# A change to a kernel

A Trainium2 kernel in raw Bass. Each change is traced through the code before it is run; then its result is given, and at the end why.

## The inputs

From the reference program:

~~~python
kernel_name = 'mk_early_fusion_d1_tok_img1024_r4_052d98'
~~~

The reference program's inputs, by name, type and shape:

~~~text
x: float32 [64, 3, 96, 96]
txt: float32 [64, 77, 256]
L0_tok_pixel_masks: float32 [4, 1, 168, 168]
L0_tok_conv_w: float32 [256, 3, 14, 14]
L0_tok_class_emb: float32 [256]
L0_tok_la_ln_q_g: float32 [256]
L0_tok_la_ln_q_b: float32 [256]
L0_tok_la_wq: float32 [256, 256]
L0_tok_la_ln_kv_g: float32 [256]
L0_tok_la_ln_kv_b: float32 [256]
L0_tok_la_wkv: float32 [256, 512]
L0_tok_la_proj_w: float32 [256, 256]
L0_tok_la_proj_b: float32 [256]
L0_tok_ga_ln_q_g: float32 [256]
L0_tok_ga_ln_q_b: float32 [256]
L0_tok_ga_wq: float32 [256, 256]
L0_tok_ga_ln_kv_g: float32 [256]
L0_tok_ga_ln_kv_b: float32 [256]
L0_tok_ga_wkv: float32 [256, 512]
L0_tok_ga_proj_w: float32 [256, 256]
L0_tok_ga_proj_b: float32 [256]
L0_tok_mod_w: float32 [256, 256]
L0_tok_mod_b: float32 [256]
L0_attn_ln_g: float32 [256]
L0_attn_ln_b: float32 [256]
L0_attn_w_qkv: float32 [256, 768]
L0_attn_b_qkv: float32 [768]
L0_attn_w_rel: float32 [16, 16]
L0_attn_w_out: float32 [256, 256]
L0_attn_b_out: float32 [256]
L0_ffn_expert_weights: float32 [2048, 2]
L0_ffn_expert_indices: int32 [2048, 2]
L0_ffn_w1_A: float32 [512, 256]
L0_ffn_w1_B: float32 [512, 1024]
L0_ffn_w2_A: float32 [512, 1024]
L0_ffn_w2_B: float32 [512, 256]
~~~

## The kernel

This version passes the check below. Parts that the changes do not touch are left out, as marked.

~~~python
from contextlib import ExitStack
import math
import numpy as np
import concourse.bass as bass
from concourse import mybir
F32, I32, U16 = mybir.dt.float32, mybir.dt.int32, mybir.dt.uint16
ALU = mybir.AluOpType
ACT = mybir.ActivationFunctionType
X = mybir.AxisListType.X
NB, CIN, IMG = 64, 3, 96
C = 256
PS, CS, WIN = 14, 3, 2
# ... lines 13 to 19 left out
NE, RANK, FF, TOPK = 8, 64, 1024, 2
NTOK = 2048
NTILE = 39
NSLOT = 48
# ... lines 24 to 37 left out
def row(ap, parts):
    return ap.rearrange("(a n) -> a n", a=1).to_broadcast([parts, ap.shape[0]])
def tokenizer_block(nc, ctx, S, I, R, A, L, big, pout, cout, ident_all, banks):
    NN = NTOK // 128 * TOPK
# ... lines 42 to 59 left out
    def sb(name, shape, dt=F32):
        return ctx.enter_context(nc.sbuf_tensor(name, shape, dt))
    wqkv, cols, mhalf = A["wqkv"], A["cols"], A["mhalf"]
    addri, entry = R["addri"], R["entry"]
    slots = R["list"].rearrange("p j -> (p j)").rearrange("(n a) -> n a", a=1)
# ... lines 65 to 68 left out
    kv_half = [A["qk"][:].rearrange("p k n -> p (k n)")[:, 0:NW * 2 * C].rearrange("p (n c) -> p n c", c=2 * C), L["kv"]]
    kv = kv_half[0]
    cwT = sb("cwT", [PCH, 5, C])
    red = sb("red", [128, 2, C])
    wq = sb("wq", [128, 2, C]); wkv = sb("wkv", [128, 2, 2 * C])
    gwq = sb("gwq", [128, 2, C])
    early = sb("early", [128, 4 * 4 * T])
    shiftb = early[:, 0:1024].rearrange("p (k c n) -> p k c n", k=4, c=2)
    bq_row = early[:, 1024:1024 + C]
    gbq_row = sb("gbq_row", [128, C])
    pj_row = sb("pj_row", [128, C]); gpj_row = sb("gpj_row", [HB, C])
    cls = sb("cls", [128, C])
    gq = sb("gq", [128, C]); wg1 = sb("wg1", [128, 2, C]); wgs0 = sb("wgs0", [128, 2, H8])
    PS8 = [banks[:, k, :] for k in range(8)]
    upper = sb("upper", [128, 128]); ones = sb("r_ones", [128, 128]); steps = sb("steps", [128, NSLOT + NN])
    keep = sb("keep", [128, NE, NN])
    ei = sb("ei", [128, NN], I32); ef = sb("ef", [128, NN]); ec = sb("ec", [128, NN]); ew = sb("ew", [128, NN])
    ok = sb("ok", [128, NN])
    hit, total, upto, rank, more = (kv[:, k, 0:NE * NN].rearrange("p (e n) -> p e n", e=NE) for k in range(5))
    ntile = sb("ntile", [128, NE]); tend = sb("tend", [128, NE]); base = sb("base", [128, NE]); one8 = sb("one8", [128, NE])
    past = sb("past", [128, NSLOT, NE]); tef = sb("tef", [128, NSLOT])
    pos = sb("pos", [128, NN]); posi = R["slot_of"]
    ti = sb("ti", [128, NN], I32); pi = sb("pi", [128, NN], I32); tf = sb("tf", [128, NN]); pf = sb("pf", [128, NN])
    addr = sb("addr", [128, NN])
    fused = R["fused"].rearrange("(b t) c -> b t c", t=T)
    def gain(k, c):
        return cols[:, 4 * k + c:4 * k + c + 1]
    def shift(k):
        return cols[:, 4 * k + 2:4 * k + 4]
    def stat_of(item):
        kind, h, k = item
        return {"kv": 10 * h + 1 + k, "q": 10 * h, "lg": 20 + h, "gq": 22}[kind]
    def token_room(n):
        return PS8[(4, 5, 2)[n]][:, 0:256]
    def quarter_room(k):
        return PS8[(0, 1, 3, 6)[k]][:, 0:4 * T]
    def sync(sp):
        sp.dma_start(cwT[:], I["conv_rows"]).then_inc(S["conv_in"], 16)
        for k, (lo, hi) in enumerate(GROUPS):
            if k == 2:
                sp.dma_start(ei[:], I["ff_expert_indices"]).then_inc(S["r_in"], 16)
                sp.dma_start(ew[:], I["ff_expert_weights"]).then_inc(S["r_in"], 16)
                sp.dma_start(steps[:], I["steps"]).then_inc(S["r_in"], 16)
                sp.dma_start(upper[:], I["upper"]).then_inc(S["r_in"], 16)
                sp.dma_start(keep[:], I["keep"]).then_inc(S["r_in"], 16)
            if k == 3:
                sp.dma_start(ident_all[:], I["ident"]).then_inc(S["ident_in"], 16)
                sp.dma_start(cols[:], I["cols"]).then_inc(S["ident_in"], 16)
                sp.dma_start(cls[:], row(I["class_emb"], 128)).then_inc(S["ident_in"], 16)
                sp.dma_start(entry[:], I["entry"]).then_inc(S["r_entry"], 16)
                sp.dma_start(R["list"], I["unfilled"]).then_inc(S["r_entry"], 16)
            if k == 4:
                sp.dma_start(wq[:], I["la_wq"].rearrange("(c p) n -> p c n", p=128)).then_inc(S["law_in"], 16)
                sp.dma_start(wkv[:], I["la_wkv"].rearrange("(c p) n -> p c n", p=128)).then_inc(S["law_in"], 16)
            sp.dma_start(patches[:, lo:hi, :, :], I["patches"][:, lo:hi, :, :]).then_inc(S["img_in%d" % k], 16)
        sp.dma_start(wqkv[:], I["at_w_qkv"].rearrange("(c p) n -> p c n", p=128)).then_inc(S["wqkv_in"], 16)
        sp.dma_start(gwq[:], I["ga_wq"].rearrange("(c p) n -> p c n", p=128)).then_inc(S["gaw_in"], 16)
        sp.dma_start(gwkv[:], I["ga_wkv"].rearrange("(c p) n -> p c n", p=128)).then_inc(S["gaw_in"], 16)
        for name, tile in (("la_proj_w", wpj), ("mod_w", wmod), ("ga_proj_w", gwpj)):
            sp.dma_start(tile[:], I[name].rearrange("(c p) n -> p c n", p=128)).then_inc(S["prw_in"], 16)
        sp.dma_start(pj_row[:], row(I["la_proj_b"], 128)).then_inc(S["prw_in"], 16)
        sp.dma_start(mod_row[:], row(I["mod_b"], 128)).then_inc(S["prw_in"], 16)
        sp.dma_start(gpj_row[:], row(I["ga_proj_b"], HB)).then_inc(S["prw_in"], 16)
        sp.dma_start(sel[:], I["sel"]).then_inc(S["prw_in"], 16)
        sp.dma_start(A["wout"][:], I["at_w_out"].rearrange("(c p) n -> p c n", p=128)).then_inc(S["a_w_in"], 16)
        sp.dma_start(A["out_row"][:], row(I["at_b_out"], 128)).then_inc(S["a_w_in"], 16)
# ... lines 135 to 143 stand in the diff
        sp.wait_ge(S["cout_ready"], 1)
        sp.dma_start(fused[0:HB, HW, :], cout[:, 0, :]).then_inc(S["tok_out0"], 16)
        sp.wait_ge(S["txt_in"], 16)
        sp.wait_ge(S["conv_done"], 18)
        sp.wait_ge(S["tok_out0"], 16 * 5)
        for k, (lo, hi) in enumerate(H_LOADS[:NFIRST]):
            sp.dma_start(H[:, lo:hi, :], R["fused"][128 * lo:128 * hi, :].rearrange("(n p) c -> p n c", p=128)).then_inc(S["h_in%d" % k], 16)
# ... lines 151 to 157 stand in the diff
            a, b = stat_of(first), stat_of(last) + 1
            pool.wait_ge(S["mv_ready"], mv_count[last])
            pool.tensor_scalar(rs[:, a:b], mv[:, a:b, 1], EPS, 1.0, ALU.add, ALU.mult).then_inc(S["vareps"], 1)
            pool.wait_ge(S["vareps"], n + 1)
            pool.tensor_tensor(rs[:, a:b], rs[:, a:b], mhalf[:, 0:b - a], ALU.pow).then_inc(S["rs_ready"], 1)
        def add_patch(h, k):
            pool.wait_ge(S["pe_ready"], 9 * h + k + 1)
            if k > 1:
                pool.wait_ge(S["red_sum"], 8 * h + k - 1)
            pool.tensor_tensor(red[:, h, :], pe[:, 0, :] if k == 1 else red[:, h, :], pe[:, k, :], ALU.add).then_inc(S["red_sum"], 1)
        def residual(h):
            pool.wait_ge(S["prw_in"], 16 * 7)
            pool.wait_ge(S["red_ready"], h + 1)
            pool.tensor_tensor(lout[:, h, :], red[:, h, :], pj_row[:], ALU.add).then_inc(S["res_row"], 1)
        def list_entries(lo, hi):
            for k in range(lo, hi):
                pool.indirect_dma_start(out=slots, out_offset=bass.IndirectOffsetOnAxis(addri[:, k:k + 1], 0),
                                        in_=entry[:, k:k + 1], in_offset=None).then_inc(S["r_listed"], 16)
        def three_rst(n):
            rst3 = A["rst6"][:, n:n + 3]
            pool.wait_ge(S["a_mv_ready"], n + 3)
            pool.tensor_scalar(rst3, A["mv6"][:, n:n + 3, 1], 1.0 + EPS, EPS * EPS, ALU.mult, ALU.add).then_inc(S["a_var"], 3)
            pool.wait_ge(S["a_var"], n + 3)
            pool.tensor_tensor(rst3, rst3, mhalf[:], ALU.pow).then_inc(S["a_rst"], 3)
        def prepare(n):
            pool.wait_ge(S["a_rst"], 6)
            pool.wait_ge(S["xT_done"], n - 2)
            pool.tensor_scalar(A["xh"][:, n % 3, :], H[:, n, :], A["mv6"][:, n, 0:1], A["rst6"][:, n:n + 1], ALU.subtract, ALU.mult).then_inc(S["xh_ready"], 1)
        rstd(0)
        for k in range(1, NW):
            add_patch(0, k)
            if k % 3 == 2:
                rstd(1 + k // 3)
        rstd(4)
        residual(0)
        pool.wait_ge(S["r_entry"], 32)
        pool.wait_ge(S["r_addr"], 1)
        list_entries(0, NFRONT)
        for k in range(1, NW):
            if k == 8:
                rstd(7)
            add_patch(1, k)
            if k == 2:
                rstd(5)
            if k == 5:
                rstd(6)
        rstd(8)
        rstd(9)
        residual(1)
        list_entries(NFRONT, NN)
        three_rst(0)
        three_rst(3)
        prepare(3)
        prepare(4)
        prepare(5)
    def tensor(te):
        def keep_busy(room, n):
            for _ in range(n):
                te.matmul(room[:, 0:128], ones[:], ones[:], start=True, stop=True)
        def conv(n):
            if n == 0:
                te.wait_ge(S["ones_set"], 1)
                keep_busy(PS8[0], 18)
                te.wait_ge(S["conv_in"], 16)
            for k, (lo, hi) in enumerate(GROUPS):
                if n == lo:
# ... lines 224 to 273 left out
        def turn_token(n):
# ... lines 275 to 282 left out
            for c in range(2):
                mm = te.transpose(token_room(n)[:, c * 128:c * 128 + 128], A["xh"][:, n % 3, c * 128:c * 128 + 128], ident_all[:])
# ... lines 285 to 411 left out
    def scalar(act):
# ... lines 413 to 479 left out
        for n in range(11, 22):
# ... lines 481 to 490 left out
            if n == 14:
                act.wait_ge(S["bias_read"], 1)
                act.activation(A["bvb"][:], cols[:, 24:26].unsqueeze(2).to_broadcast([128, 2, 128]), ACT.Copy).then_inc(S["bvb_ready"], 1)
# ... lines 494 to 506 left out
    def vector(v):
# ... lines 508 to 518 left out
        v.tensor_tensor(R["weight"][:], ok[:], ew[:], ALU.mult)
# ... lines 520 to 524 left out
        rchain(v.tensor_tensor_scan(upto.rearrange("p e n -> p (e n)"), keep[:].rearrange("p e n -> p (e n)"),
                                   total.rearrange("p e n -> p (e n)"), 0.0, ALU.mult, ALU.add))
        rchain(v.tensor_tensor(more, upto[:, :, NN - 1:NN].to_broadcast([128, NE, NN]),
                              steps[:, NSLOT:].unsqueeze(1).to_broadcast([128, NE, NN]), ALU.is_gt))
        rchain(v.tensor_reduce(ntile[:], more, X, ALU.add))
        rchain(v.tensor_tensor_scan(tend[:], one8[:], ntile[:], 0.0, ALU.mult, ALU.add))
        rchain(v.tensor_tensor(past[:], tend[:].unsqueeze(1).to_broadcast([128, NSLOT, NE]),
                              steps[:, 0:NSLOT].unsqueeze(2).to_broadcast([128, NSLOT, NE]), ALU.is_le))
        rchain(v.tensor_reduce(tef[:], past[:], X, ALU.add))
        rchain(v.tensor_scalar(tef[:], tef[:], float(NE - 1), None, ALU.min))
        rchain(v.tensor_copy(R["tile_expert"][:], tef[:]))
# ... lines 536 to 540 left out
        rchain(v.tensor_tensor(rank, rank, base[:].unsqueeze(2).to_broadcast([128, NE, NN]), ALU.add))
# ... lines 542 to 550 left out
        def chain(ins):
            chain.n += 1
            ins.then_inc(S["tk_step"], 1)
            v.wait_ge(S["tk_step"], chain.n)
        chain.n = 0
        def statistics(item, src):
            k = stat_of(item)
            chain(v.bn_stats(stats[:, k, :], src))
            v.bn_aggr(mv[:, k, :], stats[:, k, :]).then_inc(S["mv_ready"], 1)
        def patch_stats(n):
            v.wait_ge(S["pe_ready"], n + 1)
            statistics(("kv", n // 9, n % 9), pe[:, n % 9, :])
        def mean_patch(h):
            v.wait_ge(S["red_sum"], 8 * h + 8)
            v.tensor_scalar(red[:, h, :], red[:, h, :], 1.0 / NW, None, ALU.mult).then_inc(S["red_ready"], 1)
            v.wait_ge(S["red_ready"], h + 1)
            statistics(("q", h, 0), red[:, h, :])
        def normalise(n):
            kind, h, k = items[n]
            src = {"kv": pe[:, k, :], "q": red[:, h, :], "gq": cls[:], "lg": lout[:, h, :]}[kind]
            m = stat_of(items[n])
            v.wait_ge(S["rs_ready"], rs_count[items[n]])
            if n >= 2:
                v.wait_ge(S["xT_ps"], n - 1)
            v.tensor_scalar(xn[:, n % 2, :], src, mv[:, m, 0:1], rs[:, m:m + 1], ALU.subtract, ALU.mult).then_inc(S["xn_ready"], 1)
        def consume(n):
            kind, h, k = items[n]
            bank = PS8[6 + n % 2]
            v.wait_ge(S["proj_ps"], n + 1)
            if kind == "kv":
                v.tensor_tensor(kv_half[h][:, k, 0:C], bank[:, 0:C], bkv_row[:, 0:C], ALU.add).then_inc(S["proj_read"], 1)
            elif kind == "q":
                v.tensor_tensor(qv[:], bank[:, 0:C], bq_row, ALU.add).then_inc(S["proj_read"], 1)
            elif kind == "gq":
                v.tensor_tensor(gq[:], bank[:, 0:C], gbq_row[:], ALU.add).then_inc(S["proj_read"], 1)
            else:
                v.tensor_scalar(sg[:], bank[0:H8, C:C + 128], bs[:], None, ALU.add)
                v.tensor_tensor(gv[:], bank[:, 0:C], gbv_row[:], ALU.add).then_inc(S["proj_read"], 1)
            v.wait_ge(S["proj_read"], n + 1)
        def dots(h, k):
            part = kv_half[h]
            chain(v.tensor_tensor(part[:, k, 0:C], part[:, k, 0:C], qv[:], ALU.mult))
            chain(v.tensor_reduce(sc[:, k, :], part[:, k, 0:C].rearrange("p (h d) -> p h d", h=H8), X, ALU.add))
        def softmax_shift():
            chain(v.tensor_scalar(sc[:], sc[:], float(C) ** -0.5, None, ALU.mult))
            chain(v.tensor_reduce(sx[:], sc[:].rearrange("p n h -> p h n"), X, ALU.max))
            v.tensor_tensor(sc[:], sc[:], sx[:].unsqueeze(1).to_broadcast([128, NW, H8]), ALU.subtract).then_inc(S["sc_shifted"], 1)
        def softmax_divide(h):
            v.wait_ge(S["sc_exp"], h + 1)
            chain(v.tensor_reduce(ssum[:], sc[:].rearrange("p n h -> p h n"), X, ALU.add))
            chain(v.reciprocal(rsum[:], ssum[:]))
            chain(v.tensor_tensor(sc[:], sc[:], rsum[:].unsqueeze(1).to_broadcast([128, NW, H8]), ALU.mult))
        def weigh(h):
            v.wait_ge(S["v_read"], NW * (h + 1))
            vals = kv[:, :, C:2 * C].rearrange("p n (h d) -> p n h d", h=H8)
            chain(v.tensor_tensor(vals, vals, sc[:].unsqueeze(3).to_broadcast([128, NW, H8, DH8]), ALU.mult))
        def token_stats(n):
            v.wait_ge(S["h_in%d" % sum(n >= lo for lo, _ in H_LOADS[1:])], 16)
            v.bn_stats(A["stats"][:, n % 2, :], H[:, n, :]).then_inc(S["a_st"], 1)
            v.wait_ge(S["a_st"], n + 1)
            v.bn_aggr(A["mv6"][:, n, :], A["stats"][:, n % 2, :]).then_inc(S["a_mv_ready"], 1)
        def normal_stats(n):
            v.wait_ge(S["h_in%d" % sum(n >= lo for lo, _ in H_LOADS[1:])], 16)
            v.bn_stats(A["stats"][:, n % 2, :], H[:, n, :]).then_inc(S["a_st"], 1)
            v.wait_ge(S["a_st"], n + 1)
# ... lines 616 to 623 stand in the diff
            dst, scal, add, t = (A["qT"], A["ownq"], A["qadd"], k) if k < 2 else (A["kT"], A["own"], A["kadd"], k - 2)
            v.wait_ge(S["qk_done"], k + 1)
            v.wait_ge(S["kadd_half"], 1)
            v.wait_ge(S["a_step"], 3)
            for a in range(2):
                ins = v.scalar_tensor_tensor(out=dst[:, 0, a, t, :].rearrange("p (b t) -> p b t", b=4),
                                             in0=quarter_room(k).rearrange("p (b t) -> p b t", b=4),
                                             scalar=scal[:, a:a + 1], in1=add[:, a, t, :].unsqueeze(1).to_broadcast([128, 4, T]),
                                             op0=ALU.mult, op1=ALU.add)
            ins.then_inc(S["psQ_dve"], 1)
        def window_sum(h):
            vals = kv[:, :, C:2 * C]
            chain(v.tensor_tensor(vals[:, 0:4, :], vals[:, 0:4, :], vals[:, 4:8, :], ALU.add))
            chain(v.tensor_tensor(vals[:, 0:2, :], vals[:, 0:2, :], vals[:, 2:4, :], ALU.add))
            chain(v.tensor_tensor(vals[:, 0, :], vals[:, 0, :], vals[:, 1, :], ALU.add))
            chain(v.tensor_tensor(agg[:], vals[:, 0, :], vals[:, 8, :], ALU.add))
            v.tensor_tensor(agg[:], agg[:], bkv_row[:, C:2 * C], ALU.add).then_inc(S["agg_ready"], 1)
        def local_residual(h):
            v.wait_ge(S["tail_ps"], 7 * h + 2)
            v.wait_ge(S["res_row"], h + 1)
            v.tensor_tensor(lout[:, h, :], lout[:, h, :], PS8[5][:, 0:C], ALU.add).then_inc(S["lout_ready"], 1)
            v.wait_ge(S["lout_ready"], h + 1)
        def patch_row(h):
            v.wait_ge(S["tail_ps"], 7 * h + 4)
            v.tensor_tensor(pout[:, h, :], PS8[5][:, 0:C], mod_row[:], ALU.add).then_inc(S["pout_ready"], 1)
        def global_shift(h):
            s3 = sg[:].rearrange("p (w b) -> p w b", w=HW)
            chain(v.tensor_reduce(sgx[:], s3.rearrange("p w b -> p b w"), X, ALU.max))
            v.tensor_tensor(s3, s3, sgx[:].unsqueeze(1).to_broadcast([H8, HW, HB]), ALU.subtract).then_inc(S["sg_shifted"], 1)
        def global_divide(h):
            s3 = sg[:].rearrange("p (w b) -> p w b", w=HW)
            v.wait_ge(S["tail_act"], 4 * h + 3)
            chain(v.tensor_reduce(sgs[:], s3.rearrange("p w b -> p b w"), X, ALU.add))
            chain(v.reciprocal(sgr[:], sgs[:]))
            v.tensor_tensor(s3, s3, sgr[:].unsqueeze(1).to_broadcast([H8, HW, HB]), ALU.mult).then_inc(S["sg_ready"], 1)
        def global_weigh(h):
            v.wait_ge(S["tail_ps"], 7 * h + 5)
            g3 = gv[:].rearrange("p (h d) -> p h d", h=H8)
            v.tensor_tensor(g3, g3, PS8[4][:, 0:H8].unsqueeze(2).to_broadcast([128, H8, DH8]), ALU.mult).then_inc(S["prodg_ready"], 1)
        def class_row(h):
            v.wait_ge(S["tail_ps"], 7 * h + 7)
            v.tensor_tensor(cout[:, h, :], PS8[4][0:HB, 0:C], cls_row[:], ALU.add).then_inc(S["cout_ready"], 1)
        v.wait_ge(S["ident_in"], 48)
        statistics(("gq", 0, 0), cls[:])
        for k in range(4):
            v.tensor_copy(shiftb[:, k, :, :], shift(k).unsqueeze(2).to_broadcast([128, 2, 128])).then_inc(S["shiftb_ready"], 1)
        for n in range(9):
            patch_stats(n)
            if n == 6:
                v.wait_ge(S["shift_ps"], 1)
                v.tensor_copy(bq_row, PS8[4][:, 0:C]).then_inc(S["shift_rows"], 1)
                v.tensor_copy(bkv_row[:], PS8[5][:, :]).then_inc(S["shift_rows"], 1)
        v.wait_ge(S["shift_rows"], 2)
        normalise(0)
        normalise(1)
        mean_patch(0)
        for n in range(10):
            if n + 2 < 10:
                normalise(n + 2)
            consume(n)
            if n >= 3:
                dots(0, n - 3)
            if n == 8:
                v.wait_ge(S["shift_ps"], 2)
                v.tensor_copy(gbq_row[:], PS8[4][:, 0:C]).then_inc(S["shift_rows"], 1)
# ... lines 689 to 714 left out
        chain(v.tensor_tensor(wg1[:], gwkv[:, :, 0:C], gq[:].unsqueeze(1).to_broadcast([128, 2, C]), ALU.mult))
# ... lines 716 to 801 left out
def attention_space(sb):
    QT = 4 * T
    A = {"cols": sb("cols", [128, 26]), "wqkv": sb("wqkv", [128, 2, 3 * C]), "mhalf": sb("mhalf", [128, 3]),
# ... lines 805 to 810 left out
         "vs": sb("vs", [128, 3, NH, 32]), "xh": sb("xh", [128, 3, C]), "hT": sb("hT", [128, 2, 1024]), "qk": sb("qk_space", [128, 2, 8 * QT])}
# ... lines 812 to 815 left out
def attention_and_experts(nc, ctx, S, I, R, A, L, W, H, pc, ident_all, out, banks, old):
# ... lines 817 to 857 left out
    def sb(name, shape, dt=F32):
        return ctx.enter_context(nc.sbuf_tensor(name, shape, dt))
# ... lines 860 to 862 left out
    stats, mv, rst, xh, hT, qT, kT = A["stats"], A["mv"], A["rst"], A["xh"], A["hT"], A["qT"], A["kT"]
# ... lines 864 to 871 left out
    NX, NN = NTOK // 128, NTOK // 128 * TOPK
# ... lines 873 to 877 left out
    fused = R["fused"].rearrange("(b t) c -> b t c", t=T)
    NF, U = FF // 128, 4
    NPAIR = (NTILE + 1) // 2
# ... lines 881 to 888 left out
    planes = yv.rearrange("p r c -> p (r c)").bitcast(U16).rearrange("p (r k n) -> p r k n", r=4, k=4)
    fx_words = fx[:].rearrange("p r c -> p (r c)").bitcast(U16).rearrange("p (r k n l) -> p r k n l", r=2, k=2, l=2)
    turned_first, turned_next = (a[:, 0:4 * C].bitcast(U16).rearrange("p (r h k t) -> p r h k t", r=2, h=2, k=4)
                                 for a in (yv.rearrange("p r c -> p (r c)"), A["vs"][:].rearrange("p r h e -> p (r h e)")))
    pair_words = pair_xT.rearrange("p r h c t -> p (r h c t)").bitcast(U16).rearrange("p (r h c t l) -> p r h c t l", r=2, h=2, c=2, l=2)
# ... lines 894 to 906 left out
    texp = R["tile_expert"]
# ... lines 908 to 911 left out
    def halves(p):
        return [h for h in range(2) if 2 * p + h < NTILE]
# ... lines 914 to 917 left out
    def sync(sp):
        def load_tokens(k):
# ... lines 920 to 922 left out
            sp.dma_start(H[:, lo:hi, :], R["fused"][128 * lo:128 * hi, :].rearrange("(n p) c -> p n c", p=128)).then_inc(S["h_late%d" % (k % 2)], 16)
        def load(b):
# ... lines 925 to 936 left out
            if b % 2 == 1 and 25 <= b < 25 + 2 * NE:
                e = (b - 25) // 2
                sp.dma_start(W["WA"][:, e, :], I["wa"][:, e, :]).then_inc(S["f_w_in"], 16)
                sp.dma_start(W["WB"][:, e, :], I["wb"][:, e, :]).then_inc(S["f_w_in"], 16)
        def turn_pair(p):
# ... lines 942 to 950 left out
            for h in halves(p):
                j = 2 * p + h
                sp.dma_start_transpose(xT_planes(p)[:, h, :, :], R["slot_rows"][128 * j:128 * j + 128, :]).then_inc(S["pair_turned%d" % (p % 2)], 16)
# ... lines 954 to 961 left out
        def send_shares(m):
# ... lines 963 to 965 left out
            sp.dma_start(R["shares"].rearrange("(p i) -> p i", i=PIECE), den[:]).then_inc(S["rden_out"], 16)
        def spread_shares(m):
# ... lines 968 to 970 left out
            sp.dma_start(share[:].rearrange("p c t -> p (c t)"), R["shares"].rearrange("(k i) -> k i", i=4 * T).unsqueeze(1).to_broadcast([8, HD, 4 * T])
                         ).then_inc(S["share_in"], 16)
        def send_values(n):
            sp.wait_ge(S["psQ_act"], by_act["val", n])
            sp.dma_start(R["values"][128 * n:128 * n + 128, :], vs[:, n % RV, :, :].rearrange("p h e -> p (h e)")).then_inc(S["vals_sent%d" % (n % 4)], 16)
        def load_values(b):
# ... lines 977 to 980 left out
            for lo, hi in value_parts(b):
                sp.dma_start(vv[lo:hi, b % 4, :, :].rearrange("p h e -> p (h e)"), R["values"][T * b + lo:T * b + hi, :]).then_inc(S["v_in%d" % (b % 4)], 16)
        def store(n):
            sp.wait_ge(S["res_ready"], n + 1)
            if n >= NX + 4:
                sp.wait_ge(S["res_sent%d" % (n % 4)], 16 * (R["sent"](n) - 1))
# ... lines 987 to 1025 left out
        store(NTL - 1)
        for p in range(8, NPAIR):
            turn_pair(p)
        for n in range(NB * T // 128 - 4, NB * T // 128):
            sp.wait_ge(S["res_sent%d" % (n % 4)], 16 * R["sent"](n))
        for u in range(U):
            sp.wait_ge(S["y_sent%d" % u], 16 * len(range(u, NTILE, U)))
        rows = R["rows"][0:NTOK * TOPK, :].rearrange("(n p k) c -> p n k c", p=128, k=TOPK)
        for n in range(0, NX, 2):
            sp.dma_start(yg_two(n), rows[:, n:n + 2, :, :]).then_inc(S["yg_in%d" % (n // 2)], 16)
        for n in range(0, NX, 2):
            sp.wait_ge(S["both_added"], n // 2 + 1)
            sp.dma_start(tokens[n * 128:(n + 2) * 128, :].rearrange("(n p) c -> p n c", p=128), xg[:, n:n + 2, :]).then_inc(S["res_out"], 16)
        sp.wait_ge(S["res_out"], 16 * NX // 2)
    def gpsimd(pool):
        def weigh_windows(lo, hi):
            vals = L["kv"][:, lo:hi, C:2 * C].rearrange("p n (h d) -> p n h d", h=H8)
            pool.wait_ge(S["sc_divided"], 1)
            pool.tensor_tensor(vals, vals, L["sc"][:, lo:hi, :].unsqueeze(3).to_broadcast([128, hi - lo, H8, DH8]), ALU.mult).then_inc(S["weighed"], 1)
        def add_windows(step):
            vals = L["kv"][:, :, C:2 * C]
            pool.wait_ge(S["weighed"], 3 + step)
            if step == 0:
                ins = pool.tensor_tensor(vals[:, 0:4, :], vals[:, 0:4, :], vals[:, 4:8, :], ALU.add)
            elif step == 1:
                ins = pool.tensor_tensor(vals[:, 0:2, :], vals[:, 0:2, :], vals[:, 2:4, :], ALU.add)
            elif step == 2:
                ins = pool.tensor_tensor(vals[:, 0, :], vals[:, 0, :], vals[:, 1, :], ALU.add)
            else:
                ins = pool.tensor_tensor(L["agg"], vals[:, 0, :], vals[:, 8, :], ALU.add)
            ins.then_inc(S["weighed"], 1)
        def add_value_row():
            pool.wait_ge(S["weighed"], 7)
            pool.tensor_tensor(L["agg"], L["agg"], L["bkv_row"][:, C:2 * C], ALU.add).then_inc(S["agg_ready"], 1)
        def late_rstd():
            rs1 = L["rs"][:, 21:22]
            pool.wait_ge(S["mv_ready"], 23)
            pool.tensor_scalar(rs1, L["mv"][:, 21:22, 1], EPS, 1.0, ALU.add, ALU.mult).then_inc(S["vareps"], 1)
            pool.wait_ge(S["vareps"], 11)
            pool.tensor_tensor(rs1, rs1, mhalf[:, 0:1], ALU.pow).then_inc(S["rs_ready"], 1)
        def prepare(n):
            pool.wait_ge(S["a_mv_ready"], n + 1)
            pool.tensor_scalar(rst[:, n % 4:n % 4 + 1], mv[:, n % 4, 1:2], 1.0 + EPS, EPS * EPS, ALU.mult, ALU.add).then_inc(S["a_var"], 1)
            pool.wait_ge(S["a_var"], n + 1)
            pool.tensor_tensor(rst[:, n % 4:n % 4 + 1], rst[:, n % 4:n % 4 + 1], mhalf[:, 0:1], ALU.pow).then_inc(S["a_rst"], 1)
            pool.wait_ge(S["a_rst"], n + 1)
            if n >= 3:
                pool.wait_ge(S["xT_done"], n - 2)
            pool.tensor_scalar(xh[:, n % 3, :], H[:, n, :], mv[:, n % 4, 0:1], rst[:, n % 4:n % 4 + 1],
                               ALU.subtract, ALU.mult).then_inc(S["xh_ready"], 1)
        def add_row(n):
            pool.wait_ge(S["out_row_ready"], 1)
            pool.wait_ge(S["xh_ready"], n + 1)
            pool.tensor_tensor(H[:, n, :], H[:, n, :], out_row[:], ALU.add).then_inc(S["h_rowed"], 1)
        def add_project(n):
            pool.wait_ge(S["psQ_act"], by_act["project", n])
            pool.wait_ge(S["h_rowed"], n + 1)
            pool.tensor_tensor(H[:, n, :], H[:, n, :], po[:, n % 2, :], ALU.add).then_inc(S["res_ready"], 1)
        def normalise(n):
            pool.wait_ge(S["e_mv_ready"], 2 * n + 2)
            pool.tensor_scalar(ers[:, n % 2:n % 2 + 1], emv[:, n % 2, 1:2], EPS, 1.0, ALU.add, ALU.mult).then_inc(S["e_rs"], 1)
            pool.wait_ge(S["e_rs"], 2 * n + 1)
            pool.tensor_tensor(ers[:, n % 2:n % 2 + 1], ers[:, n % 2:n % 2 + 1], mhalf[:, 0:1], ALU.pow).then_inc(S["e_rs"], 1)
            pool.wait_ge(S["e_rs"], 2 * n + 2)
            if n >= 2:
                pool.wait_ge(S["fx_ready"], n - 1)
            pool.tensor_scalar(fx[:, n % 2, :], H[:, n, :], emv[:, n % 2, 0:1], ers[:, n % 2:n % 2 + 1],
                               ALU.subtract, ALU.mult).then_inc(S["fx_normed"], 1)
        def place_rows(n, k):
            if n == 0 and k == 0:
                pool.wait_ge(S["rows_set"], 16)
            pool.wait_ge(S["fx_ready"], n + 1)
            pool.indirect_dma_start(out=R["slot_rows"], out_offset=bass.IndirectOffsetOnAxis(R["slot_of"][:, TOPK * n + k:TOPK * n + k + 1], 0),
                                    in_=planes[:, n % 2, :, :].rearrange("p k n -> p (k n)"), in_offset=None).then_inc(S["fx_sent%d" % (n % 2)], 16)
        early = [n for n in range(NTL) if turn_at[n] - 1 < 0]
        for n in early[6:]:
            prepare(n)
        for b in range(NB + 1):
            if b in (3, 4, 5):
                weigh_windows(3 * (b - 3), 3 * (b - 3) + 3)
            if b == 6:
                add_windows(0)
            if b == 7:
                add_windows(1)
                add_windows(2)
            if b == 8:
                add_windows(3)
                add_value_row()
            if b == 11:
                late_rstd()
            if b == 2:
                pool.wait_ge(S["r_listed"], 16 * NN)
                pool.dma_start(R["slot_entry"][:], R["list"]).then_inc(S["r_list_in"], 16)
            for n in projected(b - 1):
                add_project(n)
            for n in turned(b + 1):
                if n not in early:
                    prepare(n)
            for n in projected(b - 6):
                if n < NX:
                    place_rows(n, 0)
            for n in projected(b + 1):
                add_row(n)
            for n in projected(b - 3):
                if n < NX:
                    normalise(n)
            for n in projected(b - 6):
                if n < NX:
                    place_rows(n, 1)
        def scatter(j):
            if j == 0:
                pool.wait_ge(S["r_list_in"], 16)
            pool.wait_ge(S["y_ready"], j // 2 + 1)
            pool.indirect_dma_start(out=R["rows"], out_offset=bass.IndirectOffsetOnAxis(R["slot_entry"][:, j:j + 1], 0),
                                    in_=yv[:, j % 4, :], in_offset=None).then_inc(S["y_sent%d" % (j % 4)], 16)
        for n in range(NTL - 3, NTL):
            add_row(n)
        for p in range(NPAIR):
            for h in halves(p):
                scatter(2 * p + h)
            if p < 2:
                add_project(NTL - 4 + 2 * p)
                add_project(NTL - 3 + 2 * p)
    def tensor(te):
        def free(use):
            k = place[use]
            if k >= RING:
                before = uses[k - RING]
                if before[0] == "weigh":
                    te.wait_ge(S["sums_copied"], before[1] + 1)
                elif before[0] == "qk":
                    te.wait_ge(S["psQ_dve"], by_dve[before])
                elif before[0] == "turn":
                    te.wait_ge(S["probT_ready"], before[1] + 1)
                elif before[0] == "low":
                    te.wait_ge(S["t1_ready"], 1)
                elif before[0] == "agg":
                    te.wait_ge(S["tail_act"], 5)
                elif before[0] == "local":
                    te.wait_ge(S["lout_ready"], 2)
# ... lines 1166 to 1181 left out
        def xT(n):
            te.wait_ge(S["xh_ready"], n + 1)
            free(("xT", n))
            for c in range(2):
                mm = te.transpose(bank(("xT", n))[:, 128 * c:128 * c + 128], xh[:, n % 3, 128 * c:128 * c + 128], ident_all[:])
# ... lines 1187 to 1389 left out
    def scalar(act):
# ... lines 1391 to 1535 left out
        for n in range(NX):
            if n % 2 == 0:
                act.wait_ge(S["yg_in%d" % (n // 2)], 16)
            act.activation(yg(n, 1), yg(n, 1), ACT.Copy,
                           scale=R["weight"][:, 2 * n + 1:2 * n + 2]).then_inc(S["second_weighed"], 1)
    def vector(v):
# ... lines 1542 to 1552 left out
        def read_qk(q, j):
# ... lines 1554 to 1557 left out
            for a in range(2):
                ins = v.scalar_tensor_tensor(out=dst[:, q % 2, a, t, :].rearrange("p (b t) -> p b t", b=4),
                                             in0=bank(("qk", 4 * q + j))[:, 0:QT].rearrange("p (b t) -> p b t", b=4),
                                             scalar=scal[:, a:a + 1], in1=add[:, a, t, :].unsqueeze(1).to_broadcast([128, 4, T]),
                                             op0=ALU.mult, op1=ALU.add)
            ins.then_inc(S["psQ_dve"], 1)
        def shift(b, half):
# ... lines 1565 to 1570 left out
            v.tensor_tensor(prob[:, b % 2, 2 * half:2 * half + 2, :, :], s4,
                            mx[:, half, :, :].unsqueeze(3).to_broadcast([T, 2, 4, T]), ALU.subtract).then_inc(S["shifted"], 1)
# ... lines 1573 to 1621 left out
        def late(b):
# ... lines 1623 to 1628 left out
            if b == 1:
                own_step(v.tensor_scalar(sc, sc, float(C) ** -0.5, None, ALU.mult))
                own_step(v.tensor_reduce(L["sx"], sc.rearrange("p n h -> p h n"), X, ALU.max))
                v.tensor_tensor(sc, sc, L["sx"].unsqueeze(1).to_broadcast([128, NW, H8]), ALU.subtract).then_inc(S["sc_shifted"], 1)
            if b == 2:
# ... lines 1634 to 1636 left out
                v.tensor_tensor(sc, sc, L["rsum"].unsqueeze(1).to_broadcast([128, NW, H8]), ALU.mult).then_inc(S["sc_divided"], 1)
# ... lines 1638 to 1649 left out
            if b == 13:
# ... lines 1651 to 1654 left out
                v.tensor_tensor(s3, s3, L["sgx"].unsqueeze(1).to_broadcast([H8, HW, HB]), ALU.subtract).then_inc(S["sg_shifted"], 1)
            if b == 14:
# ... lines 1657 to 1659 left out
                v.tensor_tensor(s3, s3, L["sgr"].unsqueeze(1).to_broadcast([H8, HW, HB]), ALU.mult).then_inc(S["sg_ready"], 1)
            if b == 15:
# ... lines 1662 to 1664 left out
                v.tensor_tensor(g3, g3, bank(("shares", 0))[:, 0:H8].unsqueeze(2).to_broadcast([128, H8, DH8]), ALU.mult).then_inc(S["prodg_ready"], 1)
# ... lines 1666 to 1673 left out
                invert(b // 2 - 2)
            shift(b, 1)
            for n in turned(b + 2):
                if n not in early:
                    normal_stats(n)
            if b == 0:
                late(0)
                read_qk(1, 0)
            if (b + 1) // 4 + 1 < NQ:
                read_qk((b + 1) // 4 + 1, (b + 1) % 4)
            if b > 0:
                late(b)
            for n in projected(b - 2):
                if n < NX:
                    expert_stats(n)
            if b == NB - 1:
                v.wait_ge(S["f_w_in"], 32 * NE)
                owners[0] = experts(0)
                own_wa(0, owners[0])
            if b >= 5 and b % 2 == 1:
                divide(b // 2 - 2)
        own_wb(0, owners[0])
        invert(NB // 2 - 2)
        owners[1] = experts(1)
        own_wa(1, owners[1])
        owners[2] = experts(2)
        own_wb(1, owners[1])
        divide(NB // 2 - 2)
        copy_t2(0)
        invert(NB // 2 - 1)
        for p in range(1, NPAIR):
            if p + 1 < NPAIR:
                own_wa(p + 1, owners[p + 1])
                if p + 2 < NPAIR:
                    owners[p + 2] = experts(p + 2)
                own_wb(p + 1, owners[p + 1])
            copy_t2(p)
            if p == 1:
                divide(NB // 2 - 1)
        for n in range(0, NX, 2):
            v.wait_ge(S["yg_in%d" % (n // 2)], 16)
            for k in range(n, n + 2):
                v.scalar_tensor_tensor(out=xg[:, k, :], in0=yg(k, 0), scalar=R["weight"][:, 2 * k:2 * k + 1],
                                       in1=xg[:, k, :], op0=ALU.mult, op1=ALU.add).then_inc(S["first_added"], 1)
            v.wait_ge(S["first_added"], n + 2)
            v.wait_ge(S["second_weighed"], n + 2)
            v.tensor_tensor(xg[:, n:n + 2, :], xg[:, n:n + 2, :], yg_two(n)[:, :, 1, :], ALU.add).then_inc(S["both_added"], 1)
    return sync, gpsimd, tensor, scalar, vector
def shape_constants():
    half = HD // 2
    pos = np.arange(T, dtype=np.float64)[None, :]
    freq = np.exp(np.arange(0, HD, 2, dtype=np.float64) * (-np.log(10000.0) / HD))[:, None]
    sin, cos = np.sin(pos * freq), np.cos(pos * freq)
    qrel, kt0, kt1 = (np.zeros((128, 2, T), np.float32) for _ in range(3))
    own = np.zeros((128, 2), np.float32)
    for a in range(2):
        for g in range(HG):
            mine, lo = 32 * g + HD * a, 32 * g + HD * (1 - a)
            own[mine:mine + HD, a] = 1.0
            qrel[lo:lo + half, a], qrel[lo + half:lo + HD, a] = sin, cos
            kt0[lo:lo + half, a], kt1[lo:lo + half, a] = cos, sin
            kt0[lo + half:lo + HD, a], kt1[lo + half:lo + HD, a] = -sin, cos
    nn = NTOK // 128 * TOPK
    n, k = np.arange(nn) // TOPK, np.arange(nn) % TOPK
    entry = ((n * 128 + np.arange(128)[:, None]) * TOPK + k).astype(np.int32)
    unfilled = (NTOK * TOPK + np.arange(NSLOT) * 128 + np.arange(128)[:, None]).astype(np.int32)
# ... lines 1740 to 1746 stand in the diff
def patch_rows(x):
    s = CS * PS
    a = np.asarray(x)[:, :, :WIN * s, :WIN * s].reshape(2, NB // 2, CIN, WIN, CS, PS, WIN, CS, PS)
    a = a.transpose(2, 5, 8, 0, 4, 7, 3, 6, 1).reshape(PIX, 2 * NW, 128)
    a = np.concatenate([a, np.zeros((5 * PCH - PIX, 2 * NW, 128), a.dtype)])
    return a.reshape(5, PCH, 2 * NW, 128).transpose(1, 2, 0, 3)
def conv_rows(w):
    a = np.asarray(w).reshape(C, PIX).T
    a = np.concatenate([a, np.zeros((5 * PCH - PIX, C), a.dtype)])
    return a.reshape(5, PCH, C).transpose(1, 0, 2)
def columns(inputs):
    names = ["L0_tok_%s_ln_%s_%s" % (s, w, p) for s in ("la", "ga") for w in ("q", "kv") for p in "gb"]
    return np.concatenate([np.asarray(inputs[n]).reshape(-1, 128).T for n in names + ["L0_attn_ln_g", "L0_attn_ln_b", "L0_attn_b_qkv"]], axis=1)
def relative_rows(w_rel):
    half = HD // 2
    laid = np.zeros((128, 2, 2, 2), np.float32)
    for a in range(2):
        for g in range(HG):
            for k in range(2):
                lo = 32 * g + HD * (1 - a) + half * k
                for t in range(2):
                    for par in range(2):
                        laid[lo:lo + half, a, t, par] = w_rel[par::2, 8 * t + 2 * g + a]
    return laid
def build(nc, I, out):
    with ExitStack() as ctx:
        S = Semaphores(nc, ctx)
        ident_all = ctx.enter_context(nc.sbuf_tensor("ident_all", [128, 128], F32))
        R = {"list": nc.dram_tensor("slot_list", (128, NSLOT), I32, kind="Internal").ap(),
             "rows": nc.dram_tensor("entry_rows", (NTOK * TOPK + NSLOT * 128, C), F32, kind="Internal").ap(),
             "shares": nc.dram_tensor("shares", (2 * NH * T,), F32, kind="Internal").ap(),
             "values": nc.dram_tensor("value_rows", (NB * T, 32 * NH), F32, kind="Internal").ap(),
             "slot_rows": nc.dram_tensor("slot_rows", (NTILE * 128, 2 * C), U16, kind="Internal").ap(),
             "sent": lambda n: n // 4 - NTOK // 128 // 4 + 1,
             "fused": nc.dram_tensor("fused_rows", (NB * T, C), F32, kind="Internal").ap(),
             "weight": ctx.enter_context(nc.sbuf_tensor("entry_weight", [128, NTOK // 128 * TOPK], F32)),
             "tile_expert": ctx.enter_context(nc.sbuf_tensor("tile_expert", [128, NSLOT], I32)),
             "slot_entry": ctx.enter_context(nc.sbuf_tensor("slot_entry", [128, NSLOT], I32)),
             "addri": ctx.enter_context(nc.sbuf_tensor("addri", [128, NTOK // 128 * TOPK], I32)),
             "entry": ctx.enter_context(nc.sbuf_tensor("entry", [128, NTOK // 128 * TOPK], I32)),
             "slot_of": ctx.enter_context(nc.sbuf_tensor("slot_of", [128, NTOK // 128 * TOPK], I32))}
        with ExitStack() as front:
            def sb(name, shape, dt=F32):
                return front.enter_context(nc.sbuf_tensor(name, shape, dt))
            A = attention_space(sb)
            big = front.enter_context(nc.sbuf_tensor("big", [128, 18 * 5 * 128], F32))
            H = big[:, 0:NB * T // 128 * C].rearrange("p (n c) -> p n c", c=C)
            pc = front.enter_context(nc.sbuf_tensor("pc", [128, 4, C], F32))
            pout, cout = pc[:, 0:2, :], pc[0:NB // 2, 2:4, :]
            room = front.enter_context(nc.sbuf_tensor("ex_weights", [128, 2 * NE * 640], F32))
            L = late_space(room, big)
            banks = front.enter_context(nc.psum_tensor("banks", [128, 8, 512], F32))
            first, old = tokenizer_block(nc, front, S, I, R, A, L, big, pout, cout, ident_all, banks)
            W = {"WA": room[:, 0:NE * 640].rearrange("p (e c) -> p e c", e=NE),
                 "WB": room[:, NE * 640:2 * NE * 640].rearrange("p (e c) -> p e c", e=NE)}
            then = attention_and_experts(nc, front, S, I, R, A, L, W, H, pc, ident_all, out, banks, old)
            block = front.enter_context(nc.Block())
            @block.sync
            def _(sp):
                first[0](sp)
                then[0](sp)
            @block.gpsimd
            def _(pool):
                first[1](pool)
                then[1](pool)
# ... lines 1812 to 1823 left out
def kernel(**inputs):
# ... lines 1825 to 1827 left out
    arrays, I = {}, {}
    def give(name, a):
        a = np.ascontiguousarray(a)
        arrays["in_" + name] = a
        I[name] = nc.dram_tensor("in_" + name, a.shape, mybir.dt.from_np(a.dtype), kind="ExternalInput").ap()
# ... lines 1833 to 1835 left out
    w1a = np.asarray(inputs["L0_ffn_w1_A"]).reshape(NE, RANK, 2, 128).transpose(3, 0, 2, 1)
    w2a = np.asarray(inputs["L0_ffn_w2_A"]).reshape(NE, RANK, FF // 128, 128).transpose(3, 0, 2, 1)
    give("wa", np.concatenate([w1a.reshape(128, NE, 2 * RANK), w2a.reshape(128, NE, FF // 128 * RANK)], axis=2))
    wide = np.concatenate([np.asarray(inputs["L0_ffn_w1_B"]), np.asarray(inputs["L0_ffn_w2_B"])], axis=1)
    give("wb", wide.reshape(NE, RANK, 2, 640).transpose(2, 1, 0, 3).reshape(128, NE, 640))
    give("wrel", relative_rows(np.asarray(inputs["L0_attn_w_rel"])))
    for name in ("L0_ffn_expert_weights", "L0_ffn_expert_indices"):
        give(name.replace("L0_ffn_", "ff_"), np.asarray(inputs[name]).reshape(NTOK // 128, 128, TOPK).transpose(1, 0, 2).reshape(128, -1))
# ... lines 1844 to 1850 left out
    build(nc, I, out)
    r = _run(nc, [arrays], core_ids=[0])
    return r.results[0]["out"]
~~~

## The check

Each version is built for the chip and then run in the instruction-level simulator with its race detector on. The run must end, and the outputs must be finite and agree with the reference within bounds. A version can fail by a data race, a semaphore race, a deadlock, NaN or inf, wrong values, a read of memory that it has not written, or a refusal by the build. The simulator fills memory that was never written with NaN and refuses most reads of bytes that still belong to an earlier tile. The race detector takes semaphore waits and drains, with what follows from them, as order. Queue order serves between TensorE's matmuls and transposes, except in the row-tile case below; on another engine it does not order a compute instruction's write after an earlier compute instruction's read, whatever the distance. It also counts as data races, when nothing orders them, two engines on one PSUM bank and 32-partition quadrant, reads included; two matmuls from different row tiles of one tiling mode into one bank and quadrant; and two Pool instructions in which different Q7 cores both read or both write the same 16 partitions, the cores being counted from each operand's start partition. A wait on an engine's compute instruction covers its earlier compute instructions. Most reads of SBUF or PSUM bytes last written under another tensor's name are refused, padding included.

## Change 1, to the kernel above

~~~diff
--- before.py
+++ after.py
@@ -135,9 +135,7 @@
         for name in ("qrel", "kt0", "kt1", "wrel", "own"):
             sp.dma_start(A[name][:], I[name]).then_inc(S["a_w_in"], 16)
         sp.dma_start(fused[:, HW + 1:T, :], I["txt"]).then_inc(S["txt_in"], 16)
-        sp.wait_ge(S["zero_row"], 1)
-        sp.dma_start(R["slot_rows"].rearrange("(j p) c -> p j c", p=128),
-                     A["xh"][:, 0, :].bitcast(U16).unsqueeze(1).to_broadcast([128, NTILE, 2 * C])).then_inc(S["rows_set"], 16)
+        sp.dma_start(R["slot_rows"], I["zeros"]).then_inc(S["rows_set"], 16)
         sp.wait_ge(S["pout_ready"], 1)
         for w in range(HW):
             sp.dma_start(fused[0:HB, w, :], pout[HB * w:HB * w + HB, 0, :]).then_inc(S["tok_out0"], 16)
@@ -151,7 +149,6 @@
     def gpsimd(pool):
         pool.memset(mhalf[:], -0.5).then_inc(S["mhalf_set"], 1)
         pool.memset(A["vs"][:], 1.0)
-        pool.memset(A["xh"][:, 0, :], 0.0).then_inc(S["zero_row"], 1)
         pool.wait_ge(S["mhalf_set"], 1)
         def rstd(n):
             first, last = rs_order[n][0], rs_order[n][-1]
@@ -616,8 +613,6 @@
             v.bn_aggr(A["mv"][:, n % 4, :], A["stats"][:, n % 2, :]).then_inc(S["a_mv_ready"], 1)
         def token_rows(n):
             v.wait_ge(S["a_rst"], 3)
-            if n == 0:
-                v.wait_ge(S["rows_set"], 16)
             v.tensor_scalar(A["xh"][:, n, :], H[:, n, :], A["mv6"][:, n, 0:1], A["rst6"][:, n:n + 1],
                             ALU.subtract, ALU.mult).then_inc(S["xh_ready"], 1)
         def read_quarter(k):
@@ -1740,7 +1735,7 @@
     steps = np.concatenate([np.arange(NSLOT), 128 * np.arange(nn)]).astype(np.float32)
     keep = np.ones((NE, nn), np.float32)
     keep[:, 0] = 0
-    return {"entry": entry, "unfilled": unfilled, "steps": np.tile(steps, (128, 1)), "keep": np.tile(keep, (128, 1, 1)),
+    return {"zeros": np.zeros((NTILE * 128, 2 * C), np.uint16), "entry": entry, "unfilled": unfilled, "steps": np.tile(steps, (128, 1)), "keep": np.tile(keep, (128, 1, 1)),
             "upper": np.triu(np.ones((128, 128), np.float32), 1), "ident": np.eye(128, dtype=np.float32),
             "sel": np.tile(np.eye(NB // 2, dtype=np.float32), (HW, 1)), "qrel": qrel, "kt0": kt0, "kt1": kt1,
             "own": own}
~~~

### Trace

1. The hunks in order.
   - Sync queue: the wait on `S["zero_row"]` and the broadcast store from `A["xh"][:, 0, :]` go; a DRAM to DRAM copy `R["slot_rows"]` from `I["zeros"]` comes, still adding 16 to `rows_set`.
   - Pool: the memset of `A["xh"][:, 0, :]` with its `zero_row` increment goes.
   - Vector, `token_rows`: the wait `rows_set >= 16` at n == 0 goes.
   - `shape_constants`: a new key "zeros", uint16, shape (NTILE*128, 2*C) = (4992, 512).

2. Shape and dtype of the new copy. `slot_rows` is `(NTILE * 128, 2 * C), U16`, so 4992 x 512 uint16. `np.zeros((NTILE * 128, 2 * C), np.uint16)` is the same; `give` takes its dtype with `mybir.dt.from_np`, and U16 is `mybir.dt.uint16`. No cast arises, so the Sync queue may issue it.

3. Does `I["zeros"]` exist? The names "entry", "unfilled", "steps", "keep", "upper", "ident", "sel", "qrel" from the same dictionary are read as `I["entry"]`, `I["ident"]` and so on, and none of them is given by a printed line of `kernel`. The give over the dictionary is among the lines left out. `shape_constants` returns every one of those names, and all eleven keys are consumed from `I`, which fits a loop over its items; the unseen line itself is not judged. C and NTILE are module constants (256 and 39), visible inside the function; the locals there (`half`, `pos`, `n`, `k`) shadow neither.

4. Descriptor count. The Trainium skill's DMA page sets a limit of 65,535 descriptors per engine on an SP queue. The slowest dimension 4992 = 16 x 312 gives k = 16. Rows of 1024 bytes contiguous make 312 per engine plus one. If the whole is one run of 2,555,904 elements, it divides by 16 too. The limit is far off.

5. Who else waited on `zero_row`? Its printed uses are the memset's increment and the Sync wait, both removed. A semaphore that is only declared stays at 0 and no printed wait asks for it.

6. Does Pool's neighbourhood change? The queue had memsets of `mhalf`, `vs`, then `xh`, then `wait_ge(S["mhalf_set"], 1)`. That wait is on the first memset's own increment, so it still passes. But the memset of `vs` carries no increment: was the `zero_row` increment what ordered it for later users of `vs`? "A wait on an engine's compute instruction covers its earlier compute instructions", so any later Pool increment, such as `vareps` in `rstd(0)`, also covers it. Later writers of `vs` on ScalarE follow on from xT, which needs `xh_ready`; `token_rows` waits on `a_rst >= 3`, incremented by Pool in `three_rst(0)`, long after that memset. The order remains.

7. The removed Vector wait. `token_rows(0)` writes `xh[:, 0, :]`. Formerly the memset wrote it and the DMA read it; `rows_set` closed the write after read. Both accesses are gone, so is anything else in slot 0 before? Printed writers of `xh` are `token_rows(n)`, Pool's `prepare(3)` into slot 3 % 3 = 0 after `xT_done >= 1`, `prepare(4)`, `prepare(5)`, and later ones by n % 3. `token_rows(0)` is then the first writer, with a full 128 x 256 write before `turn_token` reads it. No read of unwritten bytes follows.

8. Did Vector's removed wait carry order to others? Besides the fill, the readers and writers of `slot_rows` are `place_rows` and `turn_pair`. `place_rows(0, 0)` has `pool.wait_ge(S["rows_set"], 16)` itself, still met by one DMA of 16. Later `place_rows` calls follow on the Pool queue after that wait. `turn_pair` reads rows after the scatters; its waits at lines 942 to 950 are left out, but if they ask for `fx_sent0` and `fx_sent1`, each scatter was issued after the wait on the zeroing, so the order carries through.

9. Could the Vector wait have carried Sync's earlier loads? The loads of `a_w_in`, `prw_in` have their own semaphores. `rows_set` covered Sync's wait on `zero_row`, hence Pool's memsets, which step 6 reaches by `a_rst`.

10. Hang? Sync loses a wait and gains none; the copy depends on nothing. `rows_set` reaches 16 once, and no second increment is printed.

11. Values. Unfilled slots hold zero words either way: fp32 0.0 bitcast to U16 equals uint16 zero. Scatter results for filled rows are unchanged.

12. Weighing. The riskiest access is the write of `xh` slot 0 without the `rows_set` wait; removing its old reader closes it, and `pool.wait_ge(S["rows_set"], 16)` in `place_rows` still guards the DRAM rows. The one residue is the unseen line that gives the constants. The forecast is a pass.

Verdict before the run: it passes the check (chance of passing: 92 in 100).

### Result

The version passed the check. It also gave the right result on a Trainium2 chip.

## Why change 1 passed

A near version read memory that it had not written, or went out of bounds:

~~~text
RuntimeError: Attempt to read data for DRAM tensor slot_rows accessed memory that's partially uninitialized
~~~

From that version to this one:

~~~diff
--- before.py
+++ after.py
@@ -136,4 +136,5 @@
             sp.dma_start(A[name][:], I[name]).then_inc(S["a_w_in"], 16)
         sp.dma_start(fused[:, HW + 1:T, :], I["txt"]).then_inc(S["txt_in"], 16)
+        sp.dma_start(R["slot_rows"], I["zeros"]).then_inc(S["rows_set"], 16)
         sp.wait_ge(S["pout_ready"], 1)
         for w in range(HW):
@@ -1087,4 +1088,6 @@
                                ALU.subtract, ALU.mult).then_inc(S["fx_normed"], 1)
         def place_rows(n, k):
+            if n == 0 and k == 0:
+                pool.wait_ge(S["rows_set"], 16)
             pool.wait_ge(S["fx_ready"], n + 1)
             pool.indirect_dma_start(out=R["slot_rows"], out_offset=bass.IndirectOffsetOnAxis(R["slot_of"][:, TOPK * n + k:TOPK * n + k + 1], 0),
@@ -1733,5 +1736,5 @@
     keep = np.ones((NE, nn), np.float32)
     keep[:, 0] = 0
-    return {"entry": entry, "unfilled": unfilled, "steps": np.tile(steps, (128, 1)), "keep": np.tile(keep, (128, 1, 1)),
+    return {"zeros": np.zeros((NTILE * 128, 2 * C), np.uint16), "entry": entry, "unfilled": unfilled, "steps": np.tile(steps, (128, 1)), "keep": np.tile(keep, (128, 1, 1)),
             "upper": np.triu(np.ones((128, 128), np.float32), 1), "ident": np.eye(128, dtype=np.float32),
             "sel": np.tile(np.eye(NB // 2, dtype=np.float32), (HW, 1)), "qrel": qrel, "kt0": kt0, "kt1": kt1,
~~~

The scatters cannot fill `slot_rows`. `place_rows` writes one row per entry, NTOK * TOPK = 4096, while the tensor has NTILE * 128 = 39 * 128 = 4992 rows. So 896 rows get only the fill, and `turn_pair` transposes blocks of 128 rows of it. The line that keeps this right is `sp.dma_start(R["slot_rows"], I["zeros"])`, which writes all 4992 x 512 uint16.

The near version has no such copy and no "zeros". Its message names `slot_rows` as "partially uninitialized", which fits those 896 rows; the reading instruction is not named, likely the transpose in `turn_pair`.

The fill must also land before the scatters: `pool.wait_ge(S["rows_set"], 16)` in `place_rows` at n == 0, k == 0 stands ahead of every scatter on the Pool queue. The Trainium skill's DMA page says two DMAs are not ordered by their queue and that the full increment of 16 is what shows the data landed. A version with the copy but without that wait is not run.

The wait dropped from `token_rows` guarded the old DMA's read of `xh` slot 0. With that DMA and its memset gone, nothing is left there to guard. The deciding rule, that DRAM must be written before it is read, comes from the message.

The trace in hindsight. The forecast was right. Steps 7 and 8 decided it: the old reader of `xh` slot 0 is gone, and the wait in `place_rows` still orders the fill before the scatters. The recounts hold: 4992 = 16 x 312, 2,555,904 elements, eleven old keys. Step 11 says unfilled slots keep zeros but does not count them; they are 4992 - 4096 = 896 rows, which is why the fill is needed.

Step 3 left open the unseen line that gives the constants, and the pass settles that `I["zeros"]` exists. Step 8 rested on the left-out waits in `turn_pair`; the pass and the race detector found no fault there. Step 6 leaned on unprinted writers of `vs`.

To carry over. When the source of a DRAM fill is replaced, count the rows that later scatters write against the rows read, and check that the new fill covers the rest and that the scatters still wait for its full increment. A removed wait is free only if the access it guarded went with it or another wait, an explicit drain or something else that the check counts as order still gives that order.
